# Graph aggregation with residual layer norm, then masked graph attention with normalisation

A Trainium2 kernel in raw Bass, and a series of changes to it. Each change is traced through the code, then its result is given.

The first layer walks 512-row blocks of the adjacency matrix: for ten chunks (`NC = 10`) there are `NB = 19` full blocks, a 272-row tail as block 19, and `HALVES = 20` transposes per block. Sync and scalar queues load adjacency quarters, the vector engine transposes them into the two slots of `adj_t`, and the tensor engine contracts each chunk with `h` into `acc1[par]`, adding the product of `x_t` in the same accumulation group. The scalar engine applies Relu and makes edge masks, and the vector engine packs the masks, adds the residual and normalises rows. The second layer reloads the packed masks and the normalised rows and computes attention sums through `acc2` and `ps_out`. Counting semaphores such as `half_turned`, `chunk_contracted` and `x_turned` order the engines.

## The inputs

The reference program's inputs, by name, type and shape:

~~~text
x: float32 [10000, 128]
adj: float32 [10000, 10000]
L0_gnn_item_feat: float32 [10000, 128]
L0_gnn_W_item: float32 [128, 128]
L0_gnn_b_item: float32 [128]
L0_gnn_W_user: float32 [128, 128]
L0_gnn_b_user: float32 [128]
L1_gnn_W: float32 [128, 128]
L1_gnn_a: float32 [256, 1]
~~~

## The kernel

This version passes the check below. Parts that the changes do not touch are left out, as marked.

~~~python
from contextlib import ExitStack
import concourse.bass as bass
from concourse import mybir
ALU = mybir.AluOpType
ACT = mybir.ActivationFunctionType
F32 = mybir.dt.float32
U8 = mybir.dt.uint8
U32 = mybir.dt.uint32
AX_X = mybir.AxisListType.X
P = 128
D = 128
Q = 32
A = P // Q
IB = 512
TPB = IB // P
SB = 2 * IB
SPC = 8
LN_EPS = 1e-5
SLOPE = 0.2
F_CAP = 75.0
EMPTY = 1e-18
LOWEST = -3.0e38
def resnorm_two_graph_layers(nc, x, adj, item, w_item, b_item, w_user, b_user, w_att, a_att, out):
    N = x.shape[0]
    NB = N // IB
    TAIL = N - NB * IB
    TG = -(-TAIL // Q)
    TW = TG * Q
    STEPS = -(-N // P)
    WIN = STEPS * Q
    BASE = [0, WIN, 2 * WIN, N - WIN]
    DUP = 3 * WIN - BASE[3]
    NC = -(-STEPS // SPC)
    LS = STEPS - (NC - 1) * SPC
    NP = NB * IB + IB
    HC = NC // 2
    RAW = 5
    HG = IB // Q // 2
    PW = 2 * SPC * Q
    UPB = NC
    HALVES = 2 * NC
    NK = (NB + 1) // 2
    KW = IB + TAIL
    TZ = D + 2
    OD = D + 1
    SG = 4
    SGROUPS = -(-STEPS // SG)
    S1 = 64
    SPLIT = STEPS - 2 * SPC
    ITEM_GROUPS = [(0,), (1,), (2,)] + [(c, c + 1) for c in range(3, NC - 1, 2)] + [(NC - 1,)]
    WB = IB // 4
    assert NC % 2 == 0 and NB % 2 == 1 and UPB % RAW == 0 and 0 < DUP < P and TG > HG and NK == NC
    assert TAIL == 2 * P + 16 and S1 % SG == 0 and BASE[3] + S1 * Q <= NB * IB and BASE[3] + Q * Q <= (NB - 2) * IB
    def steps_of(c):
        return SPC if c < NC - 1 else LS
    with ExitStack() as ctx:
        def sb(name, shape, dt=F32):
            return ctx.enter_context(nc.sbuf_tensor(name, shape, dt))
        def sem(name):
            return ctx.enter_context(nc.semaphore(name))
        mask_dram = nc.dram_tensor("mask_scratch", [NB + 1, P, NC * WB], U32, kind="Internal").ap()
        x1_dram = nc.dram_tensor("x1_scratch", [NP, D], F32, kind="Internal").ap()
        t_dram = nc.dram_tensor("t_scratch", [1, NP], F32, kind="Internal").ap()
        s_dram = nc.dram_tensor("s_scratch", [1, NP], F32, kind="Internal").ap()
# ... lines 65 to 124 left out
        stats = sb("stats", [P, 2 * TPB, 6])
        mv = sb("mv", [P, 2 * TPB, 2])
        std_o = sb("std_o", [P, 2 * TPB])
        rstd_o = sb("rstd_o", [P, 2 * TPB])
        mean_r = sb("mean_r", [P, 2 * TPB])
        banks = [ctx.enter_context(nc.psum_tensor(f"bank{i}", [P, IB], F32)) for i in range(8)]
        acc1 = (banks[5], banks[0])
        ps_z, ps_tst = banks[3:5], banks[2]
        ps_weights = banks[0:2]
        item_banks = (banks[4:6], banks[2:4])
        h_banks = (banks[0:2], banks[6:8])
        ps_setup = banks[6:8]
        acc2 = (banks[0:2], banks[2:4])
        ps_out = banks[4:7]
        ps_top = banks[7]
        weights_loaded = sem("weights_loaded")
# ... lines 141 to 146 left out
        z_right_made = sem("z_right_made")
        item_loaded = [sem(f"item_loaded{i}") for i in range(len(ITEM_GROUPS))]
        w_item_loaded = sem("w_item_loaded")
        vectors_loaded = sem("vectors_loaded")
        vectors_spread = sem("vectors_spread")
        vectors_sb = sem("vectors_sb")
        first_x_turned = sem("first_x_turned")
        w_item_turned = sem("w_item_turned")
        w_item_turned_sb = sem("w_item_turned_sb")
        item_turned = sem("item_turned")
        item_turned_sb = sem("item_turned_sb")
        h_product = sem("h_product")
        h_ready = sem("h_ready")
# ... lines 160 to 163 left out
        mask_made = sem("mask_made")
        packed_to_4 = sem("packed_to_4")
        packed_to_2 = sem("packed_to_2")
        packed_to_1 = sem("packed_to_1")
        masks_stored = [sem("masks_stored0"), sem("masks_stored1")]
        x_loaded = sem("x_loaded")
        x_turned = sem("x_turned")
        relu_done = sem("relu_done")
        residual_added = sem("residual_added")
        z_rows_ready = sem("z_rows_ready")
        norm1_stats = sem("norm1_stats")
        norm1_moments = sem("norm1_moments")
        norm1_deviations = sem("norm1_deviations")
# ... lines 177 to 232 left out
        def blocks(eng, body):
            body(0, 0, IB, True)
            body(1, 1, IB, False)
            body(2, 0, IB, False)
            with eng.Fori(3, NB - 1, 2) as k:
                body(k, 1, IB, False)
                body(k + 1, 0, IB, False)
            body(NB, 1, TW, False)
        def super_blocks(eng, body):
            body(0, 0, SB, True)
            body(1, 1, SB, False)
            with eng.Fori(1, NK // 2 - 1) as half:
                body(2 * half, 0, SB, False)
                body(2 * half + 1, 1, SB, False)
            body(NK - 2, 0, SB, False)
            body(NK - 1, 1, KW, False)
        def is_first(k):
            return isinstance(k, int) and k == 0
        def tiles_of(width):
            return [(t, min(P, width - t * P)) for t in range(-(-width // P))]
        PARTS = [(0, IB // P), (IB // P, len(tiles_of(KW)))]
        def last_rows(n):
            return min(P, KW - n * P)
        def last_sums_at(t):
            return (ps_out[t // 2], (t % 2) * OD) if t < PARTS[0][1] else (ps_out[2], (t - PARTS[1][0]) * OD)
        def prob_of(k, b):
            late = isinstance(k, int) and k == NK - 1 and b >= SPLIT + SPC
            return prob_late[:, b - SPLIT - SPC, :] if late else prob[:, b % SPC, :]
        def load_adjacency(eng, k, u, width, quarters):
            pair, half, slot = u // 2, u % 2, u % RAW
            cols = PW if pair < HC - 1 else (SPC + LS) * Q
            if u >= RAW:
                v = u - RAW
                eng.wait_ge(half_turned, k * HALVES + 4 * (v // 2) + v % 2 + 3)
            elif not is_first(k):
                v = u + UPB - RAW
                eng.wait_ge(half_turned, (k - 1) * HALVES + 4 * (v // 2) + v % 2 + 3)
            for a in quarters:
                lo = BASE[a] + pair * PW
                if half == 0 or width == IB:
                    src = adj[bass.ds(k * IB + half * HG * Q, HG * Q), lo:lo + cols].rearrange("(g i) w -> i g w", i=Q)
                    dst = raw[a * Q:(a + 1) * Q, slot, :, 0:cols]
                else:
                    rows = TAIL - HG * Q
                    src = adj[N - rows:N, lo:lo + cols]
                    dst = raw[a * Q:a * Q + rows, slot, 0, 0:cols]
                eng.dma_start(dst, src).then_inc(adj_loaded[slot], 16)
        def load_items(eng, group, quarters):
            chunks = ITEM_GROUPS[group]
            n = steps_of(chunks[0])
            for a in quarters:
                lo = BASE[a] + chunks[0] * SPC * Q
                rows = item[lo:lo + len(chunks) * n * Q, :]
                home = h[a * Q:(a + 1) * Q, chunks[0] * SPC:chunks[0] * SPC + len(chunks) * n, :]
                if n == SPC:
                    rows = rows.rearrange("(c j s) d -> j c (s d)", c=len(chunks), j=Q)
                    home = home.rearrange("p (c s) d -> p c (s d)", c=len(chunks))
                else:
                    rows = rows.rearrange("(s j) d -> j s d", j=Q)
                eng.dma_start(home, rows).then_inc(item_loaded[group], 16)
        def load_x(eng, k, width, quarters):
            eng.wait_ge(x_turned, k)
            blocks_in = x_in.rearrange("p (b f) -> p b f", f=Q)
            for a in quarters:
                cols = slice(a * Q, (a + 1) * Q)
                if width == IB:
                    src = x[bass.ds(k * IB, IB), cols].rearrange("(b i) f -> i b f", i=Q)
                    eng.dma_start(blocks_in[a * Q:(a + 1) * Q, :, :], src).then_inc(x_loaded, 16)
                else:
                    full = TAIL // Q
                    src = x[NB * IB:NB * IB + full * Q, cols].rearrange("(b i) f -> i b f", i=Q)
                    eng.dma_start(blocks_in[a * Q:(a + 1) * Q, 0:full, :], src).then_inc(x_loaded, 16)
                    rest = TAIL - full * Q
                    eng.dma_start(blocks_in[a * Q:a * Q + rest, full, :], x[N - rest:N, cols]).then_inc(x_loaded, 16)
        @block.sync
        def _(sp):
            sp.dma_start(w_in[:, 0, :], w_item).then_inc(w_item_loaded, 16)
            load_items(sp, 0, (0, 1))
            sp.dma_start(vectors[:, 0:D], b_item.rearrange("(a d) -> a d", a=1)).then_inc(vectors_loaded, 16)
            sp.dma_start(vectors[:, D:3 * D], a_att.rearrange("d a -> a d")).then_inc(vectors_loaded, 16)
            sp.dma_start(vectors[:, 3 * D:4 * D], b_user.rearrange("(a d) -> a d", a=1)).then_inc(vectors_loaded, 16)
            for group in range(1, len(ITEM_GROUPS)):
                load_items(sp, group, (0, 1))
            for u in range(RAW):
                load_adjacency(sp, 0, u, IB, (0, 1))
            def block_loads(k, par, width, first):
                for u in range(UPB):
                    if first and u < RAW:
                        continue
                    if u == RAW and not first:
                        load_x(sp, k, width, (0, 1))
                    load_adjacency(sp, k, u, width, (0, 1))
                    if u == RAW and first:
                        sp.dma_start(w_in[:, 1, :], w_user).then_inc(weights_loaded, 16)
                        sp.dma_start(x_in, x[0:IB, :].rearrange("(p t) d -> p (t d)", t=TPB)).then_inc(x_loaded, 16)
            blocks(sp, block_loads)
            def load_mask(k, par):
                for half in range(2):
                    src = mask_dram[bass.ds(2 * k + half, 1), :, :].rearrange("o p (c w) -> (o p) c w", w=WB)
                    sp.dma_start(packed_in[:, par, :, half * WB:(half + 1) * WB], src).then_inc(mask_loaded[par], 16)
            def load_x1(k):
                if not is_first(k):
                    sp.wait_ge(residual2_added, k)
                sp.dma_start(x1_in.rearrange("p (t d) -> p t d", d=D),
                             x1_dram[bass.ds(k * SB, SB), :].rearrange("(t p) d -> p t d", p=P)).then_inc(x1_loaded, 16)
            def load_t(part):
                for lo in ((0,) if part == 0 else (Q, 2 * Q)):
                    n = min(STEPS, lo + Q) - lo
                    for a in range(A):
                        src = t_dram[:, BASE[a] + lo * Q:BASE[a] + (lo + n) * Q].rearrange("o (s j) -> (o s) j", j=Q)
                        sp.dma_start(t_blocks[a * Q:a * Q + n, lo:lo + Q], src).then_inc(t_loaded[part], 16)
            def load_right(part):
                lo, hi = ((0, S1 // 2), (S1 // 2, S1), (S1, STEPS))[part]
                for a in range(A):
                    rows = x1_dram[BASE[a] + lo * Q:BASE[a] + hi * Q, :]
                    sp.dma_start(awh[a * Q:(a + 1) * Q, lo:hi, :], rows.rearrange("(s j) d -> j s d", j=Q)).then_inc(awh_loaded[part], 16)
            last = NB * HALVES
            sp.wait_ge(h_ready, NC)
            for half in range(2):
                sp.wait_ge(masks_stored[half], 16 * 4)
# ... lines 353 to 356 left out
            sp.wait_ge(x1_stored_dram, 16 * NB)
            sp.wait_ge(half_turned, last + 2 * 6)
            load_right(0)
            sp.wait_ge(half_turned, last + 2 * 8)
# ... lines 361 to 372 left out
            def layer2(k, par, width, first):
                if not (isinstance(k, int) and k >= NK - 1):
                    if not (isinstance(k, int) and k >= NK - 2):
                        sp.wait_ge(mask_unpacked, (k + 1) * NC)
                        load_mask(k + 2, par)
                    load_x1(k + 1)
# ... lines 379 to 387 left out
        def _(pool):
            nc.gpsimd.memset(ones[:, :], 1.0).then_inc(constants_made, 1)
            nc.gpsimd.memset(ident, 0.0).then_inc(constants_made, 1)
            pool.wait_ge(constants_made, 2)
            nc.gpsimd.affine_select(out=ident, in_=ident, compare_op=ALU.not_equal, fill=1.0, base=0,
                                    pattern=[[-1, P]], channel_multiplier=1).then_inc(constants_made, 1)
            for n in range(SPC):
                bit = 1 << (SPC - 1 - n)
                nc.gpsimd.memset(bit_of.bitcast(U8)[:, 4 * n:4 * n + 4], bit)
                last = nc.gpsimd.memset(bit_inv[:, n:STEPS:SPC], 1.0 / bit)
            last.then_inc(constants_made, 1)
            nc.gpsimd.memset(eps_col[:, :], LN_EPS)
            nc.gpsimd.memset(x1_acc[:, :], 0.0)
            nc.gpsimd.memset(t_blocks[:, :], 0.0)
            nc.gpsimd.memset(t_max[:, :], LOWEST).then_inc(constants_made, 1)
            pool.wait_ge(constants_made, 4)
            nc.gpsimd.affine_select(out=drop_last[:, :], in_=ident, compare_op=ALU.not_equal, fill=-1.0, base=1 - P,
                                    pattern=[[0, P]], channel_multiplier=1).then_inc(constants_made, 1)
            pool.wait_ge(constants_made, 6)
            nc.gpsimd.affine_select(out=drop_last[:, :], in_=drop_last[:, :], compare_op=ALU.not_equal, fill=0.0, base=2 - 2 * P,
                                    pattern=[[1, P]], channel_multiplier=1).then_inc(constants_made, 1)
            whole = DUP // Q
            pool.wait_ge(constants_made, 7)
            nc.gpsimd.memset(bit_inv[3 * Q:P, 0:whole], 0.0).then_inc(constants_made, 1)
            pool.wait_ge(constants_made, 8)
            nc.gpsimd.memset(bit_inv[3 * Q:3 * Q + DUP % Q, whole:whole + 1], 0.0).then_inc(constants_made, 1)
            pool.wait_ge(constants_made, 9)
            pool.wait_ge(h_ready, 1)
            nc.gpsimd.memset(h[3 * Q:P, 0:whole, :], 0.0).then_inc(h_cleared, 1)
            pool.wait_ge(h_cleared, 1)
            nc.gpsimd.memset(h[3 * Q:3 * Q + DUP % Q, whole:whole + 1, :], 0.0).then_inc(h_cleared, 1)
        @block.tensor
        def _(pe):
            def item_transposes(c):
                for group, chunks in enumerate(ITEM_GROUPS):
                    if c == chunks[0]:
                        pe.wait_ge(item_loaded[group], 16 * A)
                if c >= 2:
                    pe.wait_ge(item_turned_sb, c - 1)
                order = ident.rearrange("p (a g j) -> p g a j", a=A, j=Q // SPC) if steps_of(c) == SPC else ident
                for s in range(steps_of(c)):
                    to = item_banks[c % 2][s // 4][:, (s % 4) * P:(s % 4 + 1) * P]
                    mm = nc.tensor.transpose(to, h[:, c * SPC + s, :], order)
                mm.then_inc(item_turned, 1)
            def h_products(c):
                n = steps_of(c)
                pe.wait_ge(item_turned_sb, c + 1)
                if c >= 2:
                    pe.wait_ge(h_ready, c - 1)
                for s in range(n):
                    mm = nc.tensor.matmul(h_banks[c % 2][s // 4][:, (s % 4) * D:(s % 4 + 1) * D],
                                          item_t[:, c % 2, s * P:(s + 1) * P], w_t[:, 0, :], start=True, stop=True)
                mm.then_inc(h_product, 1)
            def keep_busy(bank, n):
                for _ in range(n):
                    nc.tensor.matmul(bank[:, 0:P], ones[:, :], ones[:, :], start=True, stop=True)
            pe.wait_ge(constants_made, 1)
            for a in range(A):
                rows = slice(a * Q, (a + 1) * Q)
                nc.tensor.matmul((banks[0], banks[1], banks[3], banks[6])[a][:, 0:2 * P], ones[rows, :],
                                 ones[rows, None, :].to_broadcast([Q, 2, P]), start=True, stop=True, tile_position=(a * Q, 0))
            keep_busy(banks[1], 6)
            pe.wait_ge(constants_made, 3)
            pe.wait_ge(w_item_loaded, 16)
            nc.tensor.transpose(ps_setup[0][:, 0:D], w_in[:, 0, :], ident).then_inc(w_item_turned, 1)
            item_transposes(0)
            item_transposes(1)
            pe.wait_ge(vectors_loaded, 48)
            nc.tensor.matmul(ps_setup[1][:, 0:D], ones[0:1, :], vectors[0:1, 0:D], start=True, stop=True)
            for n, lo in enumerate((2 * D, D, 3 * D)):
                mm = nc.tensor.matmul(ps_setup[1][:, D + n:D + n + 1], vectors[0:1, lo:lo + D], ones[0:1, 0:1], start=True, stop=True)
            mm.then_inc(vectors_spread, 1)
            pe.wait_ge(w_item_turned_sb, 1)
            for c in range(NC):
                if 1 <= c < NC - 1:
                    item_transposes(c + 1)
                if c == 1:
                    pe.wait_ge(vectors_sb, 1)
                h_products(c)
            def weight_products(c):
                if c == 4:
                    pe.wait_ge(h_ready, NC)
                    pe.wait_ge(weights_loaded, 16 * 2)
                    for n in (1, 2):
                        mm = nc.tensor.transpose(ps_weights[n - 1][:, 0:D], w_in[:, n, :], ident)
                    mm.then_inc(weights_turned, 1)
                if c == 5:
                    pe.wait_ge(x_loaded, 16)
                    for t in range(TPB):
                        mm = nc.tensor.transpose(banks[2][:, t * P:(t + 1) * P], x_in[:, t * D:(t + 1) * D], ident)
                    mm.then_inc(first_x_turned, 1)
                if c == 6:
                    pe.wait_ge(weights_turned_sb, 1)
                    nc.tensor.matmul(banks[3][:, 0:2], w_t[:, 2, :], a_cols[:, :], start=True, stop=True).then_inc(wa_product, 1)
                if c == 7:
                    pe.wait_ge(wa_sb, 1)
                    nc.tensor.matmul(ps_setup[0][:, 0:2], ones[:, :], w_ts[:, :], start=True, stop=True)
                    pe.wait_ge(constants_made, 7)
                    nc.tensor.matmul(ps_setup[1][:, 0:D], drop_last[:, :], w_in[:, 2, :], start=True, stop=True).then_inc(setup_products, 1)
            def z_rows(k, width):
                pe.wait_ge(residual_added, k + 1)
                if is_first(k):
                    pe.wait_ge(z_right_made, 1)
                else:
                    pe.wait_ge(x1_rows_ready, k)
                for t, m in tiles_of(width):
                    mm = nc.tensor.matmul(ps_z[t // 2][0:m, (t % 2) * TZ:(t % 2 + 1) * TZ], yz[:, t * P:t * P + m], z_right[:, :],
                                          start=True, stop=True)
                mm.then_inc(z_rows_ready, 1)
            def scores_back(k):
                pe.wait_ge(scores_made, k + 1)
                if not is_first(k):
                    pe.wait_ge(scores_sb, k)
                nc.tensor.transpose(ps_tst[0:2 * TPB, 0:P], ts_col[:, :, :].rearrange("p o t -> p (o t)"), ident).then_inc(scores_turned, 1)
            def contract(k, par, width, first):
                live = width if width == IB else TAIL
                for c in range(NC):
                    if first:
                        pe.wait_ge(h_ready, c + 1)
                        if c == 0:
                            pe.wait_ge(h_cleared, 2)
                    pe.wait_ge(half_turned, k * HALVES + 2 * c + 2)
                    if c == 0 and not (isinstance(k, int) and k < 2):
                        pe.wait_ge(relu_done, k - 1)
                    if c == (8 if first else 5):
                        pe.wait_ge(x_turned, k + 1)
                        if first:
                            pe.wait_ge(weights_turned_sb, 1)
                        nc.tensor.matmul(acc1[par][:, 0:live], w_t[:, 1, :], x_t[:, 0:live], start=False, stop=False)
                    for s in range(steps_of(c)):
                        mm = nc.tensor.matmul(acc1[par][:, 0:live], h[:, c * SPC + s, :],
                                              adj_t[:, c % 2, s * width:s * width + live],
                                              start=(c == 0 and s == 0), stop=(c == NC - 1 and s == LS - 1))
                    mm.then_inc(chunk_contracted, 1)
                    if first:
                        weight_products(c)
                    else:
                        if c == 2:
                            z_rows(k - 1, IB)
                        if c == 7:
                            scores_back(k - 1)
            blocks(pe, contract)
            keep_busy(ps_out[2], 4)
            z_rows(NB, TAIL)
            keep_busy(ps_out[2], 10)
            pe.wait_ge(top_partial, 1)
            nc.tensor.transpose(ps_top[0:1, 0:P], t_part[:, :], ident).then_inc(top_turned, 1)
            pe.wait_ge(top_found, 1)
            nc.tensor.matmul(ps_top[:, P:P + 1], ones[0:1, :], t_top[0:1, 0:1], start=True, stop=True).then_inc(top_broadcast, 1)
            scores_back(NB)
            keep_busy(ps_out[2], 15)
            def out_products(k, width):
                pe.wait_ge(sums_sb, 2 * (k + 1))
                if not is_first(k):
                    pe.wait_ge(exp_done, k)
                for t, m in tiles_of(width):
                    mm = nc.tensor.matmul(ps_out[t // 3][0:m, (t % 3) * OD:(t % 3 + 1) * OD], sums[:, t * P:t * P + m], w_fin[:, :],
                                          start=True, stop=True)
                mm.then_inc(out_product, 1)
            def layer2(k, par, width, first):
                if not (isinstance(k, int) and k < 2):
                    pe.wait_ge(sums_sb, 2 * (k - 1))
# ... lines 550 to 570 left out
            def last_products(part):
                pe.wait_ge(sums_sb, 2 * (NK - 1) + part + 1)
                for t in range(*PARTS[part]):
                    bank, at = last_sums_at(t)
                    mm = nc.tensor.matmul(bank[:, at:at + OD], sums[:, t * P:(t + 1) * P], w_fin[:, :], start=True, stop=True)
                mm.then_inc(last_product, 1)
# ... lines 577 to 584 left out
        def _(dve):
            dve.wait_ge(w_item_turned, 1)
            nc.vector.tensor_copy(w_t[:, 0, :], ps_setup[0][:, 0:D]).then_inc(w_item_turned_sb, 1)
            dve.wait_ge(vectors_spread, 1)
            nc.vector.tensor_copy(a_cols[:, :], ps_setup[1][:, D:D + 2])
# ... lines 590 to 592 left out
            def half_transposed(k, c, half, width):
                u = 2 * (c // 2) + half
                steps = steps_of(c)
                groups = HG if half == 0 or width == IB else TG - HG
                if c % 2 == 0:
                    dve.wait_ge(adj_loaded[u % RAW], (k * (UPB // RAW) + u // RAW + 1) * (16 * A))
                if half == 0 and not (is_first(k) and c < 2):
                    dve.wait_ge(chunk_contracted, k * NC + c - 1)
                    dve.wait_ge(mask_made, k * NC + c - 1)
                dst = adj_t[:, c % 2, 0:steps * width].rearrange("p (s g i) -> p s g i", s=steps, i=Q)[:, :, half * HG:half * HG + groups, :]
                src = raw[:, u % RAW, 0:groups, (c % 2) * SPC * Q:((c % 2) * SPC + steps) * Q].rearrange("p g (s i) -> p s g i", i=Q)
                nc.vector.transpose(dst, src).then_inc(half_turned, 1)
            def residual(k, width):
                dve.wait_ge(relu_done, k + 1)
                nc.vector.tensor_tensor(yz[:, 0:width], yz[:, 0:width], x_t[:, 0:width], ALU.add).then_inc(residual_added, 1)
            def x_transposed(k, width):
                if is_first(k):
                    dve.wait_ge(first_x_turned, 1)
                    nc.vector.tensor_copy(x_t.rearrange("p (i t) -> p i t", t=TPB),
                                      banks[2][:, :].rearrange("p (t i) -> p i t", t=TPB)).then_inc(x_turned, 1)
                    return
                dve.wait_ge(x_loaded, (1 if width == IB else 5) * 16 + 64 * k)
                dve.wait_ge(residual_added, k)
                nc.vector.transpose(x_t[:, 0:width], x_in[:, 0:width]).then_inc(x_turned, 1)
            def z_of(t):
                return ps_z[t // 2], (t % 2) * TZ
            def row_stats1(k, width):
                dve.wait_ge(z_rows_ready, k + 1)
                tiles = tiles_of(width)
                for t, m in tiles:
                    bank, at = z_of(t)
                    last = nc.vector.bn_stats(stats[0:m, t, :], bank[0:m, at:at + D])
                last.then_inc(norm1_stats, 1)
                dve.wait_ge(norm1_stats, k + 1)
                nc.vector.nop(nofuse=True)
                for t, m in tiles:
                    last = nc.vector.bn_aggr(mv[0:m, t, :], stats[0:m, t, :])
                last.then_inc(norm1_moments, 1)
            def scores(k, width):
                nt = len(tiles_of(width))
# ... lines 633 to 637 left out
                for q in range(-(-nt // 2)):
                    m = min(2, nt - 2 * q)
                    last = nc.vector.tensor_tensor(ts_col[:, :, 2 * q:2 * q + m].rearrange("p o t -> p t o"),
                                                   ps_z[q][:, 0:m * TZ].rearrange("p (t d) -> p t d", d=TZ)[:, :, D:TZ],
                                                   rstd_o[:, 2 * q:2 * q + m, None].to_broadcast([P, m, 2]), ALU.mult)
                last.then_inc(scores_made, 1)
                dve.wait_ge(scores_made, k + 1)
                if width == IB:
                    nc.vector.reduce_max(t_max[:, bass.ds(k, 1)], ts_col[:, 0, :], AX_X).then_inc(t_max_taken, 1)
                else:
                    nc.vector.reduce_max(t_max[:, NB:NB + 1], ts_col[:, 0, 0:2], AX_X)
                    nc.vector.tensor_copy(t_max[0:TAIL - 2 * P, NB + 1:NB + 2], ts_col[0:TAIL - 2 * P, 0, 2:3]).then_inc(t_max_taken, 1)
            def normed(k, width):
                if not is_first(k):
                    dve.wait_ge(x1_stored_dram, 16 * k)
                    dve.wait_ge(x1_summed, k)
                for t, m in tiles_of(width):
                    bank, at = z_of(t)
                    last = nc.vector.tensor_scalar(x1_rows[0:m, t, :], bank[0:m, at:at + D], mv[0:m, t, 0:1],
                                                   rstd_o[0:m, t:t + 1], ALU.subtract, ALU.mult)
                last.then_inc(x1_rows_ready, 1)
            def summed(k, width):
                dve.wait_ge(x1_rows_ready, k + 1)
                if width == IB:
                    nc.vector.tensor_tensor(x1_acc[:, :], x1_acc[:, :], x1_rows.rearrange("p t d -> p (t d)"), ALU.add).then_inc(x1_summed, 1)
                else:
                    dve.wait_ge(x1_summed, k)
                    nc.vector.tensor_tensor(x1_acc[:, 0:2 * D], x1_acc[:, 0:2 * D], x1_rows[:, 0:2, :].rearrange("p t d -> p (t d)"), ALU.add)
                    live = TAIL - 2 * P
                    nc.vector.tensor_tensor(x1_acc[0:live, 2 * D:3 * D], x1_acc[0:live, 2 * D:3 * D], x1_rows[0:live, 2, :], ALU.add).then_inc(x1_summed, 1)
            packs = packing[:, :].rearrange("p (s w) -> p s w", w=WB)
            def pack1(k, c, width):
                dve.wait_ge(mask_made, k * NC + c + 1)
                w = width // 4
                m = mask_out[:, c % 2, 0:SPC * width].bitcast(U32).rearrange("p (s w) -> p s w", s=SPC)
                nc.vector.scalar_tensor_tensor(out=packs[:, 0:4, 0:w], in0=m[:, 0:4, :], scalar=4, in1=m[:, 4:8, :],
                                               op0=ALU.logical_shift_left, op1=ALU.bitwise_or).then_inc(packed_to_4, 1)
            def pack2(k, c, width):
                dve.wait_ge(packed_to_4, k * NC + c + 1)
                w = width // 4
                nc.vector.scalar_tensor_tensor(out=packs[:, 4:6, 0:w], in0=packs[:, 0:2, 0:w], scalar=2, in1=packs[:, 2:4, 0:w],
                                               op0=ALU.logical_shift_left, op1=ALU.bitwise_or).then_inc(packed_to_2, 1)
            def pack3(k, c, width):
                dve.wait_ge(packed_to_2, k * NC + c + 1)
                if c % HC == 0 and not is_first(k):
                    dve.wait_ge(masks_stored[c // HC], 16 * k)
                w = width // 4
                at = (c % HC) * WB
                nc.vector.scalar_tensor_tensor(out=packed[:, c // HC, at:at + w], in0=packs[:, 4, 0:w], scalar=1,
                                               in1=packs[:, 5, 0:w], op0=ALU.logical_shift_left, op1=ALU.bitwise_or).then_inc(packed_to_1, 1)
            for c in range(NC):
                if c == NC - 3:
                    half_transposed(0, 0, 0, IB)
                if c == NC - 2:
                    half_transposed(0, 0, 1, IB)
                n = steps_of(c)
                dve.wait_ge(h_product, c + 1)
                for q in range(-(-n // 4)):
                    m = min(4, n - 4 * q)
                    last = nc.vector.tensor_tensor(h[:, c * SPC + 4 * q:c * SPC + 4 * q + m, :],
                                                   h_banks[c % 2][q][:, 0:m * D].rearrange("p (s d) -> p s d", d=D),
                                                   b_item_row[:, None, :].to_broadcast([P, m, D]), ALU.add)
                last.then_inc(h_ready, 1)
            def transposes(k, par, width, first):
                for c in range(NC):
# ... lines 703 to 711 left out
                        pack3(*two)
                    if not first or c >= 1:
                        pack1(*one)
                    if first and c == 5:
                        dve.wait_ge(weights_turned, 1)
                        for n in (1, 2):
                            last = nc.vector.tensor_copy(w_t[:, n, :], ps_weights[n - 1][:, 0:D])
                        last.then_inc(weights_turned_sb, 1)
                    if first and c == 7:
                        dve.wait_ge(wa_product, 1)
                        nc.vector.tensor_copy(w_ts[:, :], banks[3][:, 0:2]).then_inc(wa_sb, 1)
                    if first and c == 9:
                        dve.wait_ge(setup_products, 1)
                        nc.vector.scalar_tensor_tensor(out=z_right[:, D:TZ], in0=ps_setup[0][:, 0:2], scalar=-1.0 / D, in1=w_ts[:, :],
                                                       op0=ALU.mult, op1=ALU.add)
                        nc.vector.tensor_copy(w_fin[:, 0:D], ps_setup[1][:, 0:D])
                        nc.vector.tensor_copy(w_fin[:, D:OD], ident[:, P - 1:P]).then_inc(z_right_made, 1)
                    if not first and c == 2:
                        residual(k - 1, IB)
                    if c == (6 if first else 3):
                        x_transposed(k, width)
                    if not first:
                        if c == 4:
                            row_stats1(k - 1, IB)
                        if c == 5:
                            scores(k - 1, IB)
# ... lines 738 to 740 left out
            blocks(dve, transposes)
            def unpack(k, par, width, c, steps=None):
                w = width // 4
                lo, hi = steps or (0, steps_of(c))
                n = hi - lo
                if c == 0:
                    dve.wait_ge(mask_loaded[par], (k + 1) * 16 if par == 1 else (k + 2) * 16)
                if is_first(k) and c == 0:
                    dve.wait_ge(chunk_contracted, NC * (NB + 1))
# ... lines 750 to 770 left out
            def capped(k):
                dve.wait_ge(s_loaded[0 if is_first(k) else 1], 16)
                mine = f_row[:, 0:SB] if is_first(k) else f_row[:, bass.ds(k * SB, SB)]
                nc.vector.tensor_scalar(mine, mine, shift[:, 2:3], None, ALU.min).then_inc(s_capped, 1)
            def ab_columns(part):
                lo, hi = (0, Q) if part == 0 else (Q, STEPS)
                dve.wait_ge(columns_made, part + 1)
                nc.vector.tensor_tensor(ab_col[:, lo:hi], a_col[:, lo:hi], bit_inv[:, lo:hi], ALU.mult).then_inc(ab_made, 1)
# ... lines 779 to 792 left out
            def denominators(bank, n):
                return bank[:, 0:n * OD].rearrange("p (t d) -> p t d", d=OD)[:, :, D:OD]
            def reciprocals_of(k, width):
                nt = len(tiles_of(width))
                dve.wait_ge(out_product, k + 1)
                for q in range(-(-nt // 3)):
                    m = min(3, nt - 3 * q)
                    last = nc.vector.reciprocal(den_inv[:, 3 * q:3 * q + m, None], denominators(ps_out[q], m))
                last.then_inc(reciprocals, 1)
# ... lines 802 to 820 left out
            def scales2(k, width):
                nt = len(tiles_of(width))
                dve.wait_ge(norm2_deviations, k + 1)
                nc.vector.reciprocal(rstd_o[:, 0:nt], std_o[:, 0:nt]).then_inc(norm2_steps, 1)
                dve.wait_ge(norm2_steps, 2 * k + 1)
                nc.vector.scalar_tensor_tensor(out=mean_r[:, 0:nt], in0=mv[:, 0:nt, 0:1].rearrange("p t o -> p (t o)"), scalar=-1.0,
                                               in1=rstd_o[:, 0:nt], op0=ALU.mult, op1=ALU.mult).then_inc(norm2_steps, 1)
# ... lines 828 to 930 left out
        def _(act):
# ... lines 932 to 936 left out
            for c in range(NC):
# ... lines 938 to 944 left out
                for q in range(-(-n // 4)):
                    m = min(4, n - 4 * q)
                    last = nc.scalar.copy(turned[:, 4 * q:4 * q + m, :], item_banks[c % 2][q][:, 0:m * P].rearrange("p (s q) -> p s q", s=m))
                last.then_inc(item_turned_sb, 1)
            for u in range(3, RAW):
                load_adjacency(act, 0, u, IB, (2, 3))
            def mask_chunk(k, c, width):
                act.wait_ge(half_turned, k * HALVES + 2 * c + 2)
                if not (is_first(k) and c < 2):
                    act.wait_ge(packed_to_4, k * NC + c - 1)
                w = steps_of(c) * width
                nc.scalar.activation(mask_out[:, c % 2, 0:w], adj_t[:, c % 2, 0:w], ACT.Sign).then_inc(mask_made, 1)
            def store_masks(k, half):
                act.wait_ge(packed_to_1, k * NC + (half + 1) * HC)
                act.dma_start(mask_dram[bass.ds(k, 1), :, half * HC * WB:(half + 1) * HC * WB].rearrange("o p w -> (o p) w"),
                              packed[:, half, :]).then_inc(masks_stored[half], 16)
            def loads_ahead(k, c, nxt):
                for u in (c + RAW - 1, c + RAW):
                    if u < UPB:
                        if u == RAW and not is_first(k):
                            load_x(act, k, IB if nxt else TW, (2, 3))
                        load_adjacency(act, k, u, IB if nxt else TW, (2, 3))
                        if u == RAW and is_first(k):
                            act.dma_start(w_in[:, 2, :], w_att).then_inc(weights_loaded, 16)
                    elif nxt:
                        load_adjacency(act, k + 1, u - UPB, nxt, (2, 3))
            def relu(k, par, width):
                act.wait_ge(chunk_contracted, NC * (k + 1))
                if not is_first(k):
                    act.wait_ge(z_rows_ready, k)
                nc.scalar.activation(yz[:, 0:width], acc1[par][:, 0:width], ACT.Relu, bias=b_user_col[:, 0:1]).then_inc(relu_done, 1)
            def deviations(k, width):
                nt = len(tiles_of(width))
                act.wait_ge(norm1_moments, k + 1)
                if not is_first(k):
                    act.wait_ge(norm1_reciprocals, k)
                nc.scalar.activation(std_o[:, 0:nt], mv[:, 0:nt, 1:2].rearrange("p t o -> p (t o)"), ACT.Sqrt,
                                     bias=eps_col[:, 0:1]).then_inc(norm1_deviations, 1)
            def x1_stored(k):
                act.wait_ge(x1_rows_ready, k + 1)
                act.dma_start(x1_dram[bass.ds(k * IB, IB), :].rearrange("(t p) d -> p t d", p=P), x1_rows).then_inc(x1_stored_dram, 16)
            def scores_out(k):
                act.wait_ge(scores_turned, k + 1)
                if not is_first(k):
                    act.wait_ge(t_stored_dram, 16 * k)
                    act.wait_ge(s_stored_dram, 16 * k)
                nc.scalar.copy(ts_row[:, :], ps_tst[0:2 * TPB, 0:P]).then_inc(scores_sb, 1)
                act.wait_ge(scores_sb, k + 1)
                act.dma_start(t_dram[:, bass.ds(k * IB, IB)].rearrange("o (t p) -> (o t) p", p=P), ts_row[0:TPB, :]).then_inc(t_stored_dram, 16)
                act.dma_start(s_dram[:, bass.ds(k * IB, IB)].rearrange("o (t p) -> (o t) p", p=P), ts_row[TPB:2 * TPB, :]).then_inc(s_stored_dram, 16)
            def layer1(k, par, width, first, nxt=IB):
                for c in range(NC):
                    if c % 2 == 1:
# ... lines 998 to 1028 left out
            def columns(part):
                lo, hi = (0, Q) if part == 0 else (Q, STEPS)
                act.wait_ge(t_cols_made, part + 1)
                t = t_cols[:, lo:hi]
                nc.scalar.activation(a_col[:, lo:hi], t, ACT.Exp, bias=shift[:, 0:1])
                nc.scalar.activation(c_col[:, lo:hi], t, ACT.Exp, bias=shift[:, 1:2], scale=-(1.0 - SLOPE)).then_inc(columns_made, 1)
            def f_part(k):
                act.wait_ge(s_capped, k + 1)
                mine = f_row[:, 0:SB] if is_first(k) else f_row[:, bass.ds(k * SB, SB)]
                nc.scalar.activation(mine, mine, ACT.Exp, bias=shift[:, 1:2], scale=1.0 - SLOPE).then_inc(f_ready, 1)
            def right_factors(lo, hi):
                for g in range(lo // SG, -(-hi // SG)):
                    n = min(hi, (g + 1) * SG)
                    for b in range(g * SG, n):
                        nc.scalar.activation(awh[:, b, 0:D - 1], awh[:, b, 0:D - 1], ACT.Copy, scale=ab_col[:, b:b + 1])
                    nc.scalar.copy(awh[:, g * SG:n, D - 1:D], ab_col[:, g * SG:n, None]).then_inc(right_ready, 1)
# ... lines 1045 to 1131 left out
_INS = ['x', 'adj', 'L0_gnn_item_feat', 'L0_gnn_W_item', 'L0_gnn_b_item', 'L0_gnn_W_user', 'L0_gnn_b_user', 'L1_gnn_W', 'L1_gnn_a']
def kernel(**inputs):
# ... lines 1134 to 1139 left out
    for name in _INS:
        a = _np.ascontiguousarray(inputs[name])
        arrays[f"in_{name}_dram"] = a
        args.append(nc.dram_tensor(f"in_{name}_dram", a.shape, _mybir.dt.from_np(a.dtype), kind="ExternalInput").ap())
    out = nc.dram_tensor("out_0_dram", inputs['x'].shape, _mybir.dt.float32, kind="ExternalOutput").ap()
# ... lines 1145 to 1148 left out
~~~

## The check

Each version is built for the chip and then run in the instruction-level simulator with its race detector on. The run must end, and the outputs must be finite and agree with the reference within bounds. A version can fail by a data race (a PSUM bank conflict among them), a semaphore race, a deadlock, NaN or inf, wrong values, a read of memory that it has not written, or a refusal by the build. The simulator fills memory that was never written with NaN and refuses most reads of bytes that still belong to an earlier tile.

## Change 1, to the kernel above

~~~diff
--- before.py
+++ after.py
@@ -131,6 +131,7 @@
         acc1 = (banks[5], banks[0])
         ps_z, ps_tst = banks[3:5], banks[2]
         ps_weights = banks[0:2]
+        ps_x = banks[1]
         item_banks = (banks[4:6], banks[2:4])
         h_banks = (banks[0:2], banks[6:8])
         ps_setup = banks[6:8]
@@ -150,7 +151,7 @@
         vectors_loaded = sem("vectors_loaded")
         vectors_spread = sem("vectors_spread")
         vectors_sb = sem("vectors_sb")
-        first_x_turned = sem("first_x_turned")
+        x_rows_turned = sem("x_rows_turned")
         w_item_turned = sem("w_item_turned")
         w_item_turned_sb = sem("w_item_turned_sb")
         item_turned = sem("item_turned")
@@ -167,6 +168,7 @@
         packed_to_1 = sem("packed_to_1")
         masks_stored = [sem("masks_stored0"), sem("masks_stored1")]
         x_loaded = sem("x_loaded")
+        first_x_loaded = sem("first_x_loaded")
         x_turned = sem("x_turned")
         relu_done = sem("relu_done")
         residual_added = sem("residual_added")
@@ -292,6 +294,7 @@
                 eng.dma_start(home, rows).then_inc(item_loaded[group], 16)
         def load_x(eng, k, width, quarters):
             eng.wait_ge(x_turned, k)
+            eng.wait_ge(half_turned, (k - 1) * HALVES + 2 * 6)
             blocks_in = x_in.rearrange("p (b f) -> p b f", f=Q)
             for a in quarters:
                 cols = slice(a * Q, (a + 1) * Q)
@@ -319,12 +322,10 @@
                 for u in range(UPB):
                     if first and u < RAW:
                         continue
-                    if u == RAW and not first:
-                        load_x(sp, k, width, (0, 1))
                     load_adjacency(sp, k, u, width, (0, 1))
                     if u == RAW and first:
                         sp.dma_start(w_in[:, 1, :], w_user).then_inc(weights_loaded, 16)
-                        sp.dma_start(x_in, x[0:IB, :].rearrange("(p t) d -> p (t d)", t=TPB)).then_inc(x_loaded, 16)
+                        sp.dma_start(x_in, x[0:IB, :].rearrange("(p t) d -> p (t d)", t=TPB)).then_inc(first_x_loaded, 16)
             blocks(sp, block_loads)
             def load_mask(k, par):
                 for half in range(2):
@@ -416,6 +417,10 @@
             nc.gpsimd.memset(h[3 * Q:P, 0:whole, :], 0.0).then_inc(h_cleared, 1)
             pool.wait_ge(h_cleared, 1)
             nc.gpsimd.memset(h[3 * Q:3 * Q + DUP % Q, whole:whole + 1, :], 0.0).then_inc(h_cleared, 1)
+            def x_loads(k, par, width, first):
+                if not first:
+                    load_x(pool, k, IB if width == IB else TW, range(A))
+            blocks(pool, x_loads)
         @block.tensor
         def _(pe):
             def item_transposes(c):
@@ -464,6 +469,10 @@
                 if c == 1:
                     pe.wait_ge(vectors_sb, 1)
                 h_products(c)
+            def x_transposes(k, live):
+                for t in range(TPB):
+                    mm = nc.tensor.transpose(ps_x[:, t * P:t * P + live], x_in[0:live, t * D:(t + 1) * D], ident[0:live, 0:live])
+                mm.then_inc(x_rows_turned, 1)
             def weight_products(c):
                 if c == 4:
                     pe.wait_ge(h_ready, NC)
@@ -472,10 +481,9 @@
                         mm = nc.tensor.transpose(ps_weights[n - 1][:, 0:D], w_in[:, n, :], ident)
                     mm.then_inc(weights_turned, 1)
                 if c == 5:
-                    pe.wait_ge(x_loaded, 16)
-                    for t in range(TPB):
-                        mm = nc.tensor.transpose(banks[2][:, t * P:(t + 1) * P], x_in[:, t * D:(t + 1) * D], ident)
-                    mm.then_inc(first_x_turned, 1)
+                    pe.wait_ge(first_x_loaded, 16)
+                    pe.wait_ge(weights_turned_sb, 1)
+                    x_transposes(0, P)
                 if c == 6:
                     pe.wait_ge(weights_turned_sb, 1)
                     nc.tensor.matmul(banks[3][:, 0:2], w_t[:, 2, :], a_cols[:, :], start=True, stop=True).then_inc(wa_product, 1)
@@ -523,6 +531,9 @@
                         weight_products(c)
                     else:
                         if c == 2:
+                            pe.wait_ge(x_loaded, 16 * k)
+                            pe.wait_ge(x_turned, k)
+                            x_transposes(k, P if width == IB else TAIL // TPB)
                             z_rows(k - 1, IB)
                         if c == 7:
                             scores_back(k - 1)
@@ -606,14 +617,12 @@
                 dve.wait_ge(relu_done, k + 1)
                 nc.vector.tensor_tensor(yz[:, 0:width], yz[:, 0:width], x_t[:, 0:width], ALU.add).then_inc(residual_added, 1)
             def x_transposed(k, width):
-                if is_first(k):
-                    dve.wait_ge(first_x_turned, 1)
-                    nc.vector.tensor_copy(x_t.rearrange("p (i t) -> p i t", t=TPB),
-                                      banks[2][:, :].rearrange("p (t i) -> p i t", t=TPB)).then_inc(x_turned, 1)
-                    return
-                dve.wait_ge(x_loaded, (1 if width == IB else 5) * 16 + 64 * k)
-                dve.wait_ge(residual_added, k)
-                nc.vector.transpose(x_t[:, 0:width], x_in[:, 0:width]).then_inc(x_turned, 1)
+                live = P if width == IB else TAIL // TPB
+                dve.wait_ge(x_rows_turned, k + 1)
+                if not is_first(k):
+                    dve.wait_ge(residual_added, k)
+                nc.vector.tensor_copy(x_t[:, 0:TPB * live].rearrange("p (i t) -> p i t", t=TPB),
+                                      ps_x[:, :].rearrange("p (t i) -> p i t", t=TPB)[:, 0:live, :]).then_inc(x_turned, 1)
             def z_of(t):
                 return ps_z[t // 2], (t % 2) * TZ
             def row_stats1(k, width):
@@ -961,8 +970,6 @@
             def loads_ahead(k, c, nxt):
                 for u in (c + RAW - 1, c + RAW):
                     if u < UPB:
-                        if u == RAW and not is_first(k):
-                            load_x(act, k, IB if nxt else TW, (2, 3))
                         load_adjacency(act, k, u, IB if nxt else TW, (2, 3))
                         if u == RAW and is_first(k):
                             act.dma_start(w_in[:, 2, :], w_att).then_inc(weights_loaded, 16)
~~~

The change issues every `load_x` from the gpsimd queue, counts the first load on `first_x_loaded`, and turns every block of `x_in` on the tensor engine through `ps_x`. Two things are to be checked: whether the layout `load_x` writes into `x_in` is the one `x_transposes` and `x_transposed` assume, and whether `x_loaded` at `16 * k` means that all loads of block `k` have landed.

`load_x` fills `blocks_in[a * Q:(a + 1) * Q, :, :]` from `"(b i) f -> i b f"`: partition 0 gets features 0 to 31 of rows 0, 32, 64 and so on, in 32-column blocks. `x_transposes` reads `x_in[0:live, t * D:(t + 1) * D]` as all 128 features of row `4p + t`, the layout of the first load only. From block 1 on, row 32 is read as further features of row 0. That is a fault of values, seen only when outputs are compared.

In block 1 gpsimd runs `load_x` over `range(A)`: four DMAs with no wait between them, each `.then_inc(x_loaded, 16)`, 64 in all. The tensor engine asks `pe.wait_ge(x_loaded, 16 * k)`, which is 16. The Trainium skill, "DMA: Bandwidth & Descriptors", states that DMAs in flight on one semaphore fill each other's counts.

Sixteen can therefore come from one quarter, or from parts of several, while `x_transposes` reads all 128 partitions. The wait does not say which load it follows. It is met in block 1, before any output exists, so this race comes first.

Verdict: it fails with a semaphore race.

Result: the version failed with a semaphore race.

~~~text
SemaphoreRace: PE (I-1092) waits for semaphore $140 x_loaded >= 16, which can be met by Pool (I-644) (incremented it to 16) and also by Pool (I-647) (incremented it to 64): on hardware the wait may pass after either.
~~~

## Change 2, to the kernel above

~~~diff
--- before.py
+++ after.py
@@ -509,7 +509,7 @@
                     pe.wait_ge(half_turned, k * HALVES + 2 * c + 2)
                     if c == 0 and not (isinstance(k, int) and k < 2):
                         pe.wait_ge(relu_done, k - 1)
-                    if c == (8 if first else 5):
+                    if c == (8 if first else 4):
                         pe.wait_ge(x_turned, k + 1)
                         if first:
                             pe.wait_ge(weights_turned_sb, 1)
~~~

The change moves the matmul of `x_t` into `acc1[par]` from chunk 5 to chunk 4 in every block but the first. Two things are to be checked: whether `x_turned` can reach `k + 1` without `chunk_contracted` counting chunk 4 or a later one of block `k`, and whether the matmul falls inside the accumulation group that chunk 0 opens in `acc1[par]`.

`x_transposed(k, width)` runs in vector trip `c == 3` and waits for `x_loaded` and `residual_added >= k`. `residual(k - 1, IB)` runs in trip 2; its `relu_done` needs `chunk_contracted` at `10k`, all of block `k - 1`. The sync half of `load_x` stands behind adjacency units 0 to 4, whose strongest wait is `half_turned >= 20k`; the scalar half comes at `u == RAW`, so `c` is 1 in `loads_ahead`.

`half_transposed` ties the vector engine to block `k`: for chunk `c` it needs chunk `c - 2` contracted. The tensor engine runs `z_rows(k - 1, IB)` after chunk 2 and waits there for `residual_added >= k`, so trip 2 can require no chunk beyond 2. One trip further adds one chunk, number 3. Chunk 4 is first needed to turn chunk 6, so `x_turned` reaches `k + 1`.

The group opens with `start` at `c == 0 and s == 0` and closes at chunk 9. The `x_t` matmul at chunk 4 has `start=False, stop=False`. Meanwhile `z_rows` writes `banks[3:5]` and `scores_back` writes `banks[2]`, leaving `acc1[par]` (`banks[5]` or `banks[0]`) alone.

Verdict: it passes the check.

Result: the version passed the check.

## Change 3, to the kernel above

~~~diff
--- before.py
+++ after.py
@@ -167,6 +167,7 @@
         packed_to_1 = sem("packed_to_1")
         masks_stored = [sem("masks_stored0"), sem("masks_stored1")]
         x_loaded = sem("x_loaded")
+        first_x_loaded = sem("first_x_loaded")
         x_turned = sem("x_turned")
         relu_done = sem("relu_done")
         residual_added = sem("residual_added")
@@ -292,6 +293,7 @@
                 eng.dma_start(home, rows).then_inc(item_loaded[group], 16)
         def load_x(eng, k, width, quarters):
             eng.wait_ge(x_turned, k)
+            eng.wait_ge(half_turned, (k - 1) * HALVES + 2 * 6)
             blocks_in = x_in.rearrange("p (b f) -> p b f", f=Q)
             for a in quarters:
                 cols = slice(a * Q, (a + 1) * Q)
@@ -319,12 +321,10 @@
                 for u in range(UPB):
                     if first and u < RAW:
                         continue
-                    if u == RAW and not first:
-                        load_x(sp, k, width, (0, 1))
                     load_adjacency(sp, k, u, width, (0, 1))
                     if u == RAW and first:
                         sp.dma_start(w_in[:, 1, :], w_user).then_inc(weights_loaded, 16)
-                        sp.dma_start(x_in, x[0:IB, :].rearrange("(p t) d -> p (t d)", t=TPB)).then_inc(x_loaded, 16)
+                        sp.dma_start(x_in, x[0:IB, :].rearrange("(p t) d -> p (t d)", t=TPB)).then_inc(first_x_loaded, 16)
             blocks(sp, block_loads)
             def load_mask(k, par):
                 for half in range(2):
@@ -416,6 +416,10 @@
             nc.gpsimd.memset(h[3 * Q:P, 0:whole, :], 0.0).then_inc(h_cleared, 1)
             pool.wait_ge(h_cleared, 1)
             nc.gpsimd.memset(h[3 * Q:3 * Q + DUP % Q, whole:whole + 1, :], 0.0).then_inc(h_cleared, 1)
+            def x_loads(k, par, width, first):
+                if not first:
+                    load_x(pool, k, IB if width == IB else TW, range(A))
+            blocks(pool, x_loads)
         @block.tensor
         def _(pe):
             def item_transposes(c):
@@ -472,7 +476,7 @@
                         mm = nc.tensor.transpose(ps_weights[n - 1][:, 0:D], w_in[:, n, :], ident)
                     mm.then_inc(weights_turned, 1)
                 if c == 5:
-                    pe.wait_ge(x_loaded, 16)
+                    pe.wait_ge(first_x_loaded, 16)
                     for t in range(TPB):
                         mm = nc.tensor.transpose(banks[2][:, t * P:(t + 1) * P], x_in[:, t * D:(t + 1) * D], ident)
                     mm.then_inc(first_x_turned, 1)
@@ -611,7 +615,7 @@
                     nc.vector.tensor_copy(x_t.rearrange("p (i t) -> p i t", t=TPB),
                                       banks[2][:, :].rearrange("p (t i) -> p i t", t=TPB)).then_inc(x_turned, 1)
                     return
-                dve.wait_ge(x_loaded, (1 if width == IB else 5) * 16 + 64 * k)
+                dve.wait_ge(x_loaded, (0 if width == IB else 64) + 64 * k)
                 dve.wait_ge(residual_added, k)
                 nc.vector.transpose(x_t[:, 0:width], x_in[:, 0:width]).then_inc(x_turned, 1)
             def z_of(t):
@@ -961,8 +965,6 @@
             def loads_ahead(k, c, nxt):
                 for u in (c + RAW - 1, c + RAW):
                     if u < UPB:
-                        if u == RAW and not is_first(k):
-                            load_x(act, k, IB if nxt else TW, (2, 3))
                         load_adjacency(act, k, u, IB if nxt else TW, (2, 3))
                         if u == RAW and is_first(k):
                             act.dma_start(w_in[:, 2, :], w_att).then_inc(weights_loaded, 16)
~~~

The change moves all `load_x` calls from the sync and scalar queues to the gpsimd queue, adds a `half_turned` wait there, and counts the first load on `first_x_loaded`. Two things are to be checked: whether the new `x_loaded` thresholds in `x_transposed` equal the full increments through block `k`, tail included, and whether the `x_turned` and `half_turned` waits in `load_x` are always reachable.

The first load now counts on `first_x_loaded`, and `pe.wait_ge(first_x_loaded, 16)` matches its one DMA. In `load_x` a full block issues four DMAs of 16, which is 64. The tail issues two per quarter, which is 128. Through full block `k` the total is `64k`, the threshold for `width == IB`. Through block 19 it is `64 * 18 + 128 = 1280`, equal to `64 + 64 * 19`. `load_x(k + 1)` cannot add early, because it waits for `x_turned >= k + 1`, which `x_transposed(k, width)` raises after its own wait. Each threshold is therefore the complete count.

`x_turned >= k` is raised by `x_transposed` in block `k - 1`, after the last read of `x_in`, so the buffer is free. `half_turned >= (k - 1) * HALVES + 12` asks for 12 of the 20 transposes of block `k - 1`. Both depend on block `k - 1`, whose own `x` load was issued earlier, by gpsimd or, for block 0, by sync, while the adjacency loads stay on sync and scalar. The consumer, `x_transposed(k, width)`, stands in block `k`. The waits form a chain from block to block with no circle.

Verdict: it passes the check.

Result: the version passed the check.

## Change 4, to the kernel above

~~~diff
--- before.py
+++ after.py
@@ -128,9 +128,8 @@
         rstd_o = sb("rstd_o", [P, 2 * TPB])
         mean_r = sb("mean_r", [P, 2 * TPB])
         banks = [ctx.enter_context(nc.psum_tensor(f"bank{i}", [P, IB], F32)) for i in range(8)]
-        acc1 = (banks[5], banks[0])
-        ps_z, ps_tst = banks[3:5], banks[2]
-        ps_weights = banks[0:2]
+        acc1 = banks[0:2]
+        ps_z, ps_tst = banks[3:5], banks[5]
         item_banks = (banks[4:6], banks[2:4])
         h_banks = (banks[0:2], banks[6:8])
         ps_setup = banks[6:8]
@@ -466,10 +465,9 @@
                 h_products(c)
             def weight_products(c):
                 if c == 4:
-                    pe.wait_ge(h_ready, NC)
                     pe.wait_ge(weights_loaded, 16 * 2)
                     for n in (1, 2):
-                        mm = nc.tensor.transpose(ps_weights[n - 1][:, 0:D], w_in[:, n, :], ident)
+                        mm = nc.tensor.transpose(banks[3 + n][:, 0:D], w_in[:, n, :], ident)
                     mm.then_inc(weights_turned, 1)
                 if c == 5:
                     pe.wait_ge(x_loaded, 16)
@@ -715,7 +713,7 @@
                     if first and c == 5:
                         dve.wait_ge(weights_turned, 1)
                         for n in (1, 2):
-                            last = nc.vector.tensor_copy(w_t[:, n, :], ps_weights[n - 1][:, 0:D])
+                            last = nc.vector.tensor_copy(w_t[:, n, :], banks[3 + n][:, 0:D])
                         last.then_inc(weights_turned_sb, 1)
                     if first and c == 7:
                         dve.wait_ge(wa_product, 1)
~~~

The change reassigns PSUM banks for `acc1`, `ps_tst` and the weight transposes, and drops the `h_ready` wait at chunk 4 of `weight_products`. Two things are to be checked: whether the vector engine's last read of `h_banks[0]` precedes the first matmul into `acc1[0]`, and whether earlier and later users of `banks[4]` and `banks[5]` are ordered against the weight transposes and `ps_tst`.

Chunk 8 of `h` is added from `h_banks[0]`, which is `banks[0:2]`. In that vector trip, `c == NC - 2`, `half_transposed(0, 0, 1, IB)` is issued before `dve.wait_ge(h_product, c + 1)` and the adds. `contract` opens block 0 with waits for `h_ready` 1, `h_cleared` 2 and `half_turned` 2, and `h_products(9)` asked only for `h_ready` 8. The adds of chunk 8 are what raise `h_ready` to 9.

So `half_turned` reaches 2 while those adds are still ahead, and the first matmul of chunk 0 may write `acc1[0]`, now `banks[0]`, while the vector engine reads `banks[0]`. Nothing orders the pair. The Trainium skill, "PSUM — Partial Sum Buffer", states that a tensor write and a vector read in one bank and quadrant raise a collision error and can corrupt the read, so a chip is harmed too.

For `banks[4]` and `banks[5]`, the scalar copies end before `item_turned_sb` 10, awaited in `h_products(9)`; `z_rows(0, IB)` waits for `z_right_made`, and `scores_back(0)` for `scores_made`, both behind the weight copies. The race lies in `banks[0]`.

Verdict: it fails with a data race.

Result: the version failed with a data race.

~~~text
PsumBankConflict: PSUM bank conflict (core 0): PE WRITE(bank0) and the earlier DVE READ(bank0) both use PSUM bank 0, partitions 0-31, and nothing orders them: the earlier instruction is DVE instruction #23 and engine PE is only synchronized with DVE instructions through #22. Two engines may not access one 2048-byte PSUM bank within the same 32-partition quadrant at the same time, reads included and whether or not their bytes overlap (here partitions 0-127 on DVE and 0-127 on PE): the bank is one single-ported RAM per partition and the hardware does not arbitrate. On trn2 the NEFF runs to completion and NRT reports TRAINIUM_NC_ERROR_TYPE_PSUM_COLLISION (NRT_EXEC_COMPLETED_WITH_ERR, code 1004), a colliding read can return corrupted data and a colliding Activation or DVE write is mostly dropped; measured for every pairing of a PE write, an Activation read or write and a DVE read or write in one block, clean across quadrants and across banks. Order the two with a semaphore wait, or put them on different banks. (neuron-cc's scheduler fences such pairs, in a pass concourse does not run; Tile serializes the accesses to each PSUM bank.)
[cut]
~~~

## Change 5, on top of change 3

~~~diff
--- before.py
+++ after.py
@@ -513,7 +513,7 @@
                     pe.wait_ge(half_turned, k * HALVES + 2 * c + 2)
                     if c == 0 and not (isinstance(k, int) and k < 2):
                         pe.wait_ge(relu_done, k - 1)
-                    if c == (8 if first else 5):
+                    if c == (8 if first else 4):
                         pe.wait_ge(x_turned, k + 1)
                         if first:
                             pe.wait_ge(weights_turned_sb, 1)
@@ -531,9 +531,7 @@
                         if c == 7:
                             scores_back(k - 1)
             blocks(pe, contract)
-            keep_busy(ps_out[2], 4)
             z_rows(NB, TAIL)
-            keep_busy(ps_out[2], 10)
             pe.wait_ge(top_partial, 1)
             nc.tensor.transpose(ps_top[0:1, 0:P], t_part[:, :], ident).then_inc(top_turned, 1)
             pe.wait_ge(top_found, 1)
~~~

The change moves the `x_t` matmul from chunk 5 to chunk 4 in blocks after the first, and removes the two `keep_busy` runs around `z_rows(NB, TAIL)`. Two things are to be checked: whether `x_turned` reaches `k + 1` without needing chunk 4 of block `k` contracted, given the waits in `load_x`, and whether no reader relies on what those runs left in `ps_out[2]`.

`load_x` on gpsimd waits for `x_turned >= k` and for `half_turned` at `20(k - 1) + 12`, both events of block `k - 1`, so `x_loaded` reaches `64k` (1280 for the tail) with no step of block `k`. `x_transposed(k, width)` stands in vector trip 3 and also needs `residual_added >= k`, raised in trip 2 after all of block `k - 1` is contracted. `half_transposed` asks, for chunk `c`, that chunk `c - 2` be contracted. `z_rows(k - 1, IB)` waits for `residual_added >= k` between chunks 2 and 3, so trip 2 needs nothing past chunk 2, and trip 3 nothing past chunk 3. `x_turned` reaches `k + 1` while the tensor engine waits ahead of chunk 4. That matmul has `start=False, stop=False`, inside the group from chunk 0 to chunk 9.

The removed runs wrote columns 0 to 127 of `ps_out[2]`, `banks[6]`, with no `then_inc`. `out_products` and `last_products` rewrite the columns they use there with `start=True`, and `reciprocals_of` reads after `out_product`. `z_rows(NB, TAIL)` keeps its waits for `residual_added` 20 and `x1_rows_ready` 19. Neither data nor order is lost.

Verdict: it passes the check.

Result: the version passed the check.

## Change 6, on top of change 2

~~~diff
--- before.py
+++ after.py
@@ -128,9 +128,8 @@
         rstd_o = sb("rstd_o", [P, 2 * TPB])
         mean_r = sb("mean_r", [P, 2 * TPB])
         banks = [ctx.enter_context(nc.psum_tensor(f"bank{i}", [P, IB], F32)) for i in range(8)]
-        acc1 = (banks[5], banks[0])
-        ps_z, ps_tst = banks[3:5], banks[2]
-        ps_weights = banks[0:2]
+        acc1 = banks[0:2]
+        ps_z, ps_tst = banks[3:5], banks[5]
         item_banks = (banks[4:6], banks[2:4])
         h_banks = (banks[0:2], banks[6:8])
         ps_setup = banks[6:8]
@@ -290,20 +289,6 @@
                 else:
                     rows = rows.rearrange("(s j) d -> j s d", j=Q)
                 eng.dma_start(home, rows).then_inc(item_loaded[group], 16)
-        def load_x(eng, k, width, quarters):
-            eng.wait_ge(x_turned, k)
-            blocks_in = x_in.rearrange("p (b f) -> p b f", f=Q)
-            for a in quarters:
-                cols = slice(a * Q, (a + 1) * Q)
-                if width == IB:
-                    src = x[bass.ds(k * IB, IB), cols].rearrange("(b i) f -> i b f", i=Q)
-                    eng.dma_start(blocks_in[a * Q:(a + 1) * Q, :, :], src).then_inc(x_loaded, 16)
-                else:
-                    full = TAIL // Q
-                    src = x[NB * IB:NB * IB + full * Q, cols].rearrange("(b i) f -> i b f", i=Q)
-                    eng.dma_start(blocks_in[a * Q:(a + 1) * Q, 0:full, :], src).then_inc(x_loaded, 16)
-                    rest = TAIL - full * Q
-                    eng.dma_start(blocks_in[a * Q:a * Q + rest, full, :], x[N - rest:N, cols]).then_inc(x_loaded, 16)
         @block.sync
         def _(sp):
             sp.dma_start(w_in[:, 0, :], w_item).then_inc(w_item_loaded, 16)
@@ -315,16 +300,29 @@
                 load_items(sp, group, (0, 1))
             for u in range(RAW):
                 load_adjacency(sp, 0, u, IB, (0, 1))
+            sp.dma_start(w_in[:, 1, :], w_user).then_inc(weights_loaded, 16)
+            sp.dma_start(x_in, x[0:IB, :].rearrange("(p t) d -> p (t d)", t=TPB)).then_inc(x_loaded, 16)
+            def load_x(k, width):
+                sp.wait_ge(x_turned, k)
+                blocks_in = x_in.rearrange("p (b f) -> p b f", f=Q)
+                for a in range(A):
+                    cols = slice(a * Q, (a + 1) * Q)
+                    if width == IB:
+                        src = x[bass.ds(k * IB, IB), cols].rearrange("(b i) f -> i b f", i=Q)
+                        sp.dma_start(blocks_in[a * Q:(a + 1) * Q, :, :], src).then_inc(x_loaded, 16)
+                    else:
+                        full = TAIL // Q
+                        src = x[NB * IB:NB * IB + full * Q, cols].rearrange("(b i) f -> i b f", i=Q)
+                        sp.dma_start(blocks_in[a * Q:(a + 1) * Q, 0:full, :], src).then_inc(x_loaded, 16)
+                        rest = TAIL - full * Q
+                        sp.dma_start(blocks_in[a * Q:a * Q + rest, full, :], x[N - rest:N, cols]).then_inc(x_loaded, 16)
             def block_loads(k, par, width, first):
                 for u in range(UPB):
                     if first and u < RAW:
                         continue
-                    if u == RAW and not first:
-                        load_x(sp, k, width, (0, 1))
+                    if u == 0:
+                        load_x(k, width)
                     load_adjacency(sp, k, u, width, (0, 1))
-                    if u == RAW and first:
-                        sp.dma_start(w_in[:, 1, :], w_user).then_inc(weights_loaded, 16)
-                        sp.dma_start(x_in, x[0:IB, :].rearrange("(p t) d -> p (t d)", t=TPB)).then_inc(x_loaded, 16)
             blocks(sp, block_loads)
             def load_mask(k, par):
                 for half in range(2):
@@ -466,10 +464,9 @@
                 h_products(c)
             def weight_products(c):
                 if c == 4:
-                    pe.wait_ge(h_ready, NC)
                     pe.wait_ge(weights_loaded, 16 * 2)
                     for n in (1, 2):
-                        mm = nc.tensor.transpose(ps_weights[n - 1][:, 0:D], w_in[:, n, :], ident)
+                        mm = nc.tensor.transpose(banks[3 + n][:, 0:D], w_in[:, n, :], ident)
                     mm.then_inc(weights_turned, 1)
                 if c == 5:
                     pe.wait_ge(x_loaded, 16)
@@ -688,7 +685,7 @@
             for c in range(NC):
                 if c == NC - 3:
                     half_transposed(0, 0, 0, IB)
-                if c == NC - 2:
+                if c == NC - 1:
                     half_transposed(0, 0, 1, IB)
                 n = steps_of(c)
                 dve.wait_ge(h_product, c + 1)
@@ -715,7 +712,7 @@
                     if first and c == 5:
                         dve.wait_ge(weights_turned, 1)
                         for n in (1, 2):
-                            last = nc.vector.tensor_copy(w_t[:, n, :], ps_weights[n - 1][:, 0:D])
+                            last = nc.vector.tensor_copy(w_t[:, n, :], banks[3 + n][:, 0:D])
                         last.then_inc(weights_turned_sb, 1)
                     if first and c == 7:
                         dve.wait_ge(wa_product, 1)
@@ -728,7 +725,7 @@
                         nc.vector.tensor_copy(w_fin[:, D:OD], ident[:, P - 1:P]).then_inc(z_right_made, 1)
                     if not first and c == 2:
                         residual(k - 1, IB)
-                    if c == (6 if first else 3):
+                    if c == (6 if first else 2):
                         x_transposed(k, width)
                     if not first:
                         if c == 4:
@@ -948,6 +945,7 @@
                 last.then_inc(item_turned_sb, 1)
             for u in range(3, RAW):
                 load_adjacency(act, 0, u, IB, (2, 3))
+            act.dma_start(w_in[:, 2, :], w_att).then_inc(weights_loaded, 16)
             def mask_chunk(k, c, width):
                 act.wait_ge(half_turned, k * HALVES + 2 * c + 2)
                 if not (is_first(k) and c < 2):
@@ -961,11 +959,7 @@
             def loads_ahead(k, c, nxt):
                 for u in (c + RAW - 1, c + RAW):
                     if u < UPB:
-                        if u == RAW and not is_first(k):
-                            load_x(act, k, IB if nxt else TW, (2, 3))
                         load_adjacency(act, k, u, IB if nxt else TW, (2, 3))
-                        if u == RAW and is_first(k):
-                            act.dma_start(w_in[:, 2, :], w_att).then_inc(weights_loaded, 16)
                     elif nxt:
                         load_adjacency(act, k + 1, u - UPB, nxt, (2, 3))
             def relu(k, par, width):
~~~

The change reassigns PSUM banks, issues all `load_x` calls from the sync queue at `u == 0`, loads weights earlier, and shifts `x_transposed` and one `half_transposed` call. Two things are to be checked: whether the vector engine's reads of `h_banks[0]` end before `contract` first writes `acc1[0]`, and whether the sync queue's `x_turned` wait is satisfiable from loads already issued.

Chunk 8 is the last one added from `h_banks[0]`, `banks[0:2]`; chunk 9 uses `banks[6:8]`. `half_transposed(0, 0, 1, IB)` now stands in trip `c == NC - 1`, behind the adds of chunk 8. The Trainium skill, "PSUM — Partial Sum Buffer", calls the vector queue strict FIFO, so `half_turned` at 2 means those reads are over, and `contract` waits for 2 before writing `acc1[0]`, `banks[0]`. Chunk 1 waits for 4, which lies behind the adds of chunk 9, so chunk 4 needs no `h_ready` wait. The scalar reads of `banks[4:6]` ended before `item_turned_sb` 10 in `h_products(9)`, and `z_rows(0, IB)` and `scores_back(0)` write `banks[4]` and `banks[5]` after `z_right_made` and `scores_made`, both behind the weight copies.

Sync issues the first `x` load, 16, before `blocks`; block 0 skips `u == 0`. In block `k`, `load_x(k, width)` waits for `x_turned >= k`. That needs `x_loaded` at `16 + 64(k - 1)`, from loads already issued on this queue, and adjacency of block `k - 1`, whose ten units also stand ahead of the wait. The tail total, `16 + 64 * 18 + 128 = 1296`, equals `80 + 64 * 19`. `weights_loaded` gets 16 from sync and 16 from scalar, making 32.

Verdict: it passes the check.

Result: the version passed the check.
